# Order of the attention tails against the queued second-routing work, and the per-engine source-order edges around the scatter DMAs

A Trainium2 kernel in Tile, reviewed for correctness before it was run.

## The reference

~~~python
import numpy as np
import jax
import jax.numpy as jnp
def _softmax(x, axis=-1):
    return jax.nn.softmax(x, axis=axis)
def _gelu(x):
    return jax.nn.gelu(x, approximate=True)
def _silu(x):
    return jax.nn.silu(x)
def _sigmoid(x):
    return jax.nn.sigmoid(x)
def _layernorm(x, axis=-1, eps=1e-05):
    m = jnp.mean(x, axis=axis, keepdims=True)
    v = jnp.var(x, axis=axis, keepdims=True)
    return (x - m) / jnp.sqrt(v + eps)
def _scatter_add(tgt, idx, src, axis=0):
    return tgt.at[idx].add(src)
def _segment_sum(src, seg, n):
    return jax.ops.segment_sum(src, seg, n)
kernel_name = 'mk_macaron_d1_jaxref_r8_ae60fc'
def setup_inputs(seed: int=0):
    np.random.seed(seed)
    _w = jnp.asarray
    def _L0_attn_setup():
        import jax, jax.numpy as jnp
        import numpy as np
        DIM = 128
        DIM_HEAD = 16
        HEADS = 8
        EPS = 1e-05
        def rms_norm(x, gamma):
            n = jnp.sqrt(jnp.sum(x * x, axis=-1, keepdims=True))
            return gamma * (x / jnp.maximum(n, 1e-12)) * x.shape[-1] ** 0.5
        def second_taylor_expansion(x):
            d = x.shape[-1]
            x0 = jnp.ones(x.shape[:-1] + (1,), dtype=x.dtype)
            x2 = jnp.einsum('...i,...j->...ij', x, x) * 0.5 ** 0.5
            x2 = x2.reshape(x.shape[:-1] + (d * d,))
            return jnp.concatenate([x0, x, x2], axis=-1)
        key = jax.random.key(seed)
        ks = jax.random.split(key, 4)
        b, n = (4, 1024)
        dim_inner = DIM_HEAD * HEADS
        x = jax.random.normal(ks[0], (b, n, DIM), dtype=jnp.float32)
        gamma = jnp.ones((DIM,), dtype=jnp.float32)
        w_q = jax.random.normal(ks[1], (DIM, dim_inner), dtype=jnp.float32) * DIM ** (-0.5)
        w_kv = jax.random.normal(ks[2], (DIM, dim_inner * 2), dtype=jnp.float32) * DIM ** (-0.5)
        w_out = jax.random.normal(ks[3], (dim_inner, DIM), dtype=jnp.float32) * dim_inner ** (-0.5)
        return {'x': x, 'gamma': gamma, 'w_q': w_q, 'w_kv': w_kv, 'w_out': w_out}
    _L0_attn_in = _L0_attn_setup()
    def _L0_ffn_setup():
        import jax, jax.numpy as jnp
        import numpy as np
        D, H, O, E, TOPK = (128, 512, 128, 8, 2)
        B, L = (2, 256)
        ROUTE_SCALE = 1.0
        key = jax.random.key(seed)
        ks = jax.random.split(key, 7)
        gb = float(np.sqrt(6.0 / (E + D)))
        return {'x': jax.random.normal(ks[0], (B, L, D), dtype=jnp.float32), 'gate_w': jax.random.uniform(ks[1], (E, D), jnp.float32, -gb, gb), 'gate_b': jnp.zeros((E,), jnp.float32), 'w1': jax.random.normal(ks[2], (E, D, H), jnp.float32) * 0.02, 'b1': jnp.zeros((E, H), jnp.float32), 'w2': jax.random.normal(ks[3], (E, H, O), jnp.float32) * 0.02, 'b2': jnp.zeros((E, O), jnp.float32)}
    _L0_ffn_in = _L0_ffn_setup()
    _d = {'L0_attn_x': _L0_attn_in['x'], 'L0_attn_gamma': _L0_attn_in['gamma'], 'L0_attn_w_q': _L0_attn_in['w_q'], 'L0_attn_w_kv': _L0_attn_in['w_kv'], 'L0_attn_w_out': _L0_attn_in['w_out'], 'L0_ffn_gate_w': _L0_ffn_in['gate_w'], 'L0_ffn_gate_b': _L0_ffn_in['gate_b'], 'L0_ffn_w1': _L0_ffn_in['w1'], 'L0_ffn_b1': _L0_ffn_in['b1'], 'L0_ffn_w2': _L0_ffn_in['w2'], 'L0_ffn_b2': _L0_ffn_in['b2']}
    _x0 = _d['L0_attn_x']
    _d['L0_attn_x'] = jax.random.normal(jax.random.fold_in(jax.random.key(seed), 1), (8, 512, 128), dtype=_x0.dtype)
    del _x0
    return _d
def reference(L0_attn_x, L0_attn_gamma, L0_attn_w_q, L0_attn_w_kv, L0_attn_w_out, L0_ffn_gate_w, L0_ffn_gate_b, L0_ffn_w1, L0_ffn_b1, L0_ffn_w2, L0_ffn_b2):
    def _L0_attn_ref(x, gamma, w_q, w_kv, w_out):
        import jax, jax.numpy as jnp
        import numpy as np
        DIM = 128
        DIM_HEAD = 16
        HEADS = 8
        EPS = 1e-05
        def rms_norm(x, gamma):
            n = jnp.sqrt(jnp.sum(x * x, axis=-1, keepdims=True))
            return gamma * (x / jnp.maximum(n, 1e-12)) * x.shape[-1] ** 0.5
        def second_taylor_expansion(x):
            d = x.shape[-1]
            x0 = jnp.ones(x.shape[:-1] + (1,), dtype=x.dtype)
            x2 = jnp.einsum('...i,...j->...ij', x, x) * 0.5 ** 0.5
            x2 = x2.reshape(x.shape[:-1] + (d * d,))
            return jnp.concatenate([x0, x, x2], axis=-1)
        b, n, _ = x.shape
        h, dh = (HEADS, DIM_HEAD)
        normed = rms_norm(x, gamma)
        q = (normed @ w_q).reshape(b, n, h, dh).transpose(0, 2, 1, 3)
        kv = (normed @ w_kv).reshape(b, n, 2, h, dh).transpose(2, 0, 3, 1, 4)
        k, v = (kv[0], kv[1])
        q = q * dh ** (-0.5)
        q = second_taylor_expansion(q)
        k = second_taylor_expansion(k)
        kv_state = jnp.einsum('bhnd,bhne->bhde', k, v)
        k_sum = jnp.sum(k, axis=2)
        den = jnp.einsum('bhnd,bhd->bhn', q, k_sum)
        qk_inv = 1.0 / jnp.maximum(den, EPS)
        out = jnp.einsum('bhnd,bhde->bhne', q, kv_state) * qk_inv[..., None]
        out = out.transpose(0, 2, 1, 3).reshape(b, n, h * dh)
        return out @ w_out
    def _L0_ffn_ref(x, gate_w, gate_b, w1, b1, w2, b2):
        import jax, jax.numpy as jnp
        import numpy as np
        D, H, O, E, TOPK = (128, 512, 128, 8, 2)
        B, L = (2, 256)
        ROUTE_SCALE = 1.0
        Bb, Ll, Dd = x.shape
        N = Bb * Ll
        x_flat = x.reshape(N, Dd)
        logits = x_flat @ gate_w.T + gate_b
        probs = jax.nn.softmax(logits * ROUTE_SCALE, axis=-1)
        topk_vals, topk_idx = jax.lax.top_k(probs, TOPK)
        dense_gate = jnp.zeros((N, E), probs.dtype).at[jnp.arange(N)[:, None], topk_idx].set(topk_vals)
        h = jax.nn.relu(jnp.einsum('nd,edh->neh', x_flat, w1) + b1)
        y = jnp.einsum('neh,eho->neo', h, w2) + b2
        out_flat = jnp.einsum('ne,neo->no', dense_gate, y)
        return out_flat.reshape(Bb, Ll, O)
    x = L0_attn_x
    x = x + 0.5 * _L0_ffn_ref(_layernorm(x, axis=-1), L0_ffn_gate_w, L0_ffn_gate_b, L0_ffn_w1, L0_ffn_b1, L0_ffn_w2, L0_ffn_b2)
    x = x + _L0_attn_ref(_layernorm(x, axis=-1), L0_attn_gamma, L0_attn_w_q, L0_attn_w_kv, L0_attn_w_out)
    x = x + 0.5 * _L0_ffn_ref(_layernorm(x, axis=-1), L0_ffn_gate_w, L0_ffn_gate_b, L0_ffn_w1, L0_ffn_b1, L0_ffn_w2, L0_ffn_b2)
    return x
_drawn_inputs = setup_inputs
def setup_inputs(seed=0):
    import zlib
    import numpy as np
    out = dict(_drawn_inputs(seed))
    spreads = {'L0_attn_gamma': (1.0, 0.2),
     'L0_ffn_gate_b': (0.0, 0.8),
     'L0_ffn_b1': (0.0, 0.49),
     'L0_ffn_b2': (0.0, 0.1)}
    factors = {}
    for name, (base, spread) in spreads.items():
        noise = np.random.default_rng([zlib.crc32(name.encode()), seed]).standard_normal(out[name].shape)
        drawn = base * np.exp(spread * noise) if base else spread * noise
        out[name] = jnp.asarray(drawn.astype(out[name].dtype))
    for name, factor in factors.items():
        out[name] = (out[name] * factor).astype(out[name].dtype)
    return out
~~~

## The kernel before

This version deadlocked:

~~~text
DeadlockException: Deadlock detected!
Tile w2t_t1_0_4_6518 (needed by I-6519, InstDMACopy from kernel.py::407) is waiting for a slot of tag 'w2t' of pool 'work' (bufs=4); all of that tag's slots are held by w2t_t1_0_0_6358, w2t_t1_0_1_6382, w2t_t1_0_2_6411, w2t_t1_0_3_6453.
Tile py_t1_0_0_6473 (needed by I-6474, InstMatmult from kernel.py::434) is waiting for a slot of tag 'acc' of pool 'ps_acc' (bufs=2); all of that tag's slots are held by pav_a_6_4_6045, pav_a_7_4_6241.
If the tiles on a line above must be live at the same time, raise bufs= for their tag or give some of them another tag.
  line 698, in kernel: with tile.TileContext(nc) as tc:
~~~

~~~python
from contextlib import ExitStack
from itertools import chain
import concourse.bass as bass
import concourse.tile as tile
from concourse import mybir
from concourse.masks import make_identity
from concourse._compat import with_exitstack
F32 = mybir.dt.float32
I32 = mybir.dt.int32
AF = mybir.ActivationFunctionType
ALU = mybir.AluOpType
AX = mybir.AxisListType
PSUM = bass.MemoryType.PSUM
P = 128
HEADS = 8
DH = 16
SLOT = 32
NS = 4
E = 8
LN_EPS = 1e-5
NORM_MIN = 1e-12
DEN_MIN = 1e-5
RSQRT_SEED = float(0x5F3759DF)
N = 256
GROUPS = 2
STEPS = 8
@with_exitstack
def macaron_kernel(ctx: ExitStack, tc: tile.TileContext, x, gamma, w_q, w_kv, w_out, gate_wT, gate_b, w1, b1T, w2, b2, out):
    nc = tc.nc
    B, S, D = x.shape
    H = w1.shape[2]
    T = S // P
    NC = H // P
    GB = B // GROUPS
    GT = GB * T
    NT = (2 * GB * S + E * (N - 1)) // N
    CAP = GB * S + N
    Q = E * NC + 1
    ROWS = E * CAP + N
    const = ctx.enter_context(tc.tile_pool(name="const", bufs=1))
    prep = ctx.enter_context(tc.tile_pool(name="prep", bufs=2))
    work = ctx.enter_context(tc.tile_pool(name="work", bufs=2))
    small = ctx.enter_context(tc.tile_pool(name="small", bufs=3))
    ps_big = ctx.enter_context(tc.tile_pool(name="ps_big", bufs=2, space=PSUM))
    ps_acc = ctx.enter_context(tc.tile_pool(name="ps_acc", bufs=2, space=PSUM))
    ps_mis = ctx.enter_context(tc.tile_pool(name="ps_mis", bufs=2, space=PSUM))
    def psum_misc(name):
        return ps_mis.tile([P, S], F32, tag="mis", name=name)
    def row(t, b):
        return t[b].rearrange("(p t) d -> p t d", t=T)
    x_all = const.tile([P, B * T, D], F32, name="x_all")
    xs = [x_all[:, bass.ts(b, T), :] for b in range(B)]
    gwT = const.tile([P, E], F32, name="gwT")
    gb = const.tile([P, 1, E], F32, name="gb")
    b1s = const.tile([P, E, NC], F32, name="b1s")
    b2rows = const.tile([Q, D], F32, name="b2rows")
    gam = const.tile([P, 1], F32, name="gam")
    wq_raw = const.tile([P, HEADS * DH], F32, name="wq_raw")
    wkv_raw = const.tile([P, 2 * HEADS * DH], F32, name="wkv_raw")
    wo = const.tile([P, D], F32, name="wo")
    nc.sync.dma_start(xs[0], row(x, 0))
    nc.scalar.dma_start(gwT, gate_wT)
    nc.scalar.dma_start(gb[:, 0, :], gate_b.partition_broadcast(P))
    nc.scalar.dma_start(b1s, b1T)
    nc.gpsimd.memset(b2rows, 0.0)
    nc.scalar.dma_start(b2rows[0 : E * NC : NC, :], b2)
    for b in range(1, B):
        nc.sync.dma_start(xs[b], row(x, b))
    nc.sync.dma_start(gam, gamma.rearrange("(d one) -> d one", one=1))
    nc.sync.dma_start(wq_raw, w_q)
    nc.sync.dma_start(wkv_raw, w_kv)
    nc.sync.dma_start(wo, w_out)
    ident = const.tile([P, P], F32, name="ident")
    make_identity(nc, ident)
    all_ones = const.tile([P, P], F32, name="all_ones")
    nc.gpsimd.memset(all_ones, 1.0)
    below = const.tile([P, P], F32, name="below")
    nc.gpsimd.affine_select(out=below, in_=all_ones, compare_op=ALU.is_gt, fill=0.0, base=0, pattern=[[1, P]], channel_multiplier=-1)
    region = const.tile([P, 1, E], F32, name="region")
    for e in range(E):
        nc.gpsimd.memset(region[:, :, e : e + 1], float(e * CAP))
    iota_n = const.tile([P, NT], F32, name="iota_n")
    iota_i = const.tile([P, NT], I32, name="iota_i")
    nc.gpsimd.iota(iota_i, pattern=[[1, NT]], base=0, channel_multiplier=0)
    nc.vector.tensor_copy(iota_n, iota_i)
    before = const.tile([Q, Q], F32, name="before")
    qi = const.tile([Q, 3], I32, name="qi")
    qf = const.tile([Q, 3], F32, name="qf")
    nc.gpsimd.iota(qi[:, 0:1], pattern=[[0, 1]], base=0, channel_multiplier=1)
    nc.vector.tensor_scalar(qi[:, 1:2], qi[:, 0:1], NC.bit_length() - 1, None, ALU.arith_shift_right)
    nc.vector.tensor_scalar(qi[:, 2:3], qi[:, 0:1], NC - 1, None, ALU.bitwise_and)
    nc.vector.tensor_copy(qf, qi)
    lead = const.tile([Q, 1], F32, name="lead")
    nc.vector.tensor_scalar(lead, qf[:, 2:3], 0.0, None, ALU.is_equal)
    qe = const.tile([Q, Q], I32, name="qe")
    nc.gpsimd.iota(qe, pattern=[[1, Q]], base=0, channel_multiplier=0)
    nc.vector.tensor_scalar(qe, qe, NC.bit_length() - 1, None, ALU.arith_shift_right)
    nc.vector.tensor_copy(before, qe)
    nc.vector.tensor_scalar(before, before, qf[:, 1:2], lead, ALU.is_gt, ALU.mult)
    chunk_of = const.tile([Q, NC, NT], F32, name="chunk_of")
    for c in range(NC):
        nc.vector.tensor_scalar(chunk_of[:, c, :], iota_n[0:Q], 0.0, float(c), ALU.mult, ALU.add)
    nc.vector.tensor_scalar(chunk_of, chunk_of, qf[:, 2:3], None, ALU.is_equal)
    last = const.tile([Q, 1], F32, name="last")
    nc.vector.tensor_scalar(last, qf[:, 1:2], float(E), None, ALU.is_equal)
    spare = const.tile([Q, 1], F32, name="spare")
    nc.vector.tensor_scalar(spare, last, 4.0 * NT, None, ALU.mult)
    which = const.tile([Q, 3], F32, name="which")
    nc.vector.tensor_scalar(which[:, 0:1], qf[:, 1:2], lead, None, ALU.mult)
    nc.vector.scalar_tensor_tensor(which[:, 0:1], last, -float(E), which[:, 0:1], ALU.mult, ALU.add)
    nc.vector.tensor_scalar(which[:, 1:2], qf[:, 1:2], float(CAP), None, ALU.mult)
    nc.vector.tensor_copy(which[:, 2:3], lead)
    steps = const.tile([1, 2 * NT], F32, name="steps")
    nc.vector.memset(steps, 0.0)
    nc.vector.tensor_scalar(steps[:, NT : 2 * NT], iota_n[0:1], float(N), None, ALU.mult)
    b1T32 = const.tile([Q, P], F32, name="b1T32")
    def last_on(engine):
        return next(i for i in reversed(nc.cur_bb.bb.instructions) if i.engine == engine)
    def apart(key, i):
        tc.declare_no_dep(i.ins, group=key, reason="rows of their own")
        tc.add_to_no_dep_group(key, i.ins)
    dram = ctx.enter_context(tc.tile_pool(name="dram", bufs=1, space=bass.MemoryType.DRAM))
    xg = [[dram.tile([ROWS, D], F32, name=f"xg{i}_{g}") for g in range(GROUPS)] for i in range(2)]
    yg = [[dram.tile([NT * N, D], F32, name=f"yg{i}_{g}") for g in range(GROUPS)] for i in range(2)]
    choices = [const.tile([P, 2, B * T, E], F32, name=f"choices{i}") for i in range(2)]
    at = [const.tile([P, 2, B * T], F32, name=f"at{i}") for i in range(2)]
    rows = [const.tile([P, 2, B * T], I32, name=f"rows{i}") for i in range(2)]
    yrows = [const.tile([P, 2, B * T], I32, name=f"yrows{i}") for i in range(2)]
    gates = [const.tile([P, 2, B * T], F32, name=f"gates{i}") for i in range(2)]
    runs = {}
    for n in (1, 2):
        runs[n] = const.tile([P, E * n * T], F32, name=f"runs{n}")
        nc.gpsimd.memset(runs[n], 1.0)
        nc.gpsimd.memset(runs[n][:, 0 : E * n * T : n * T], 0.0)
    counts = [[[const.tile([P, E], F32, name=f"counts{i}_{g}_{b}") for b in range(GB + 1)] for g in range(GROUPS)] for i in range(2)]
    nil = const.tile([P, N // P, D], F32, name="nil")
    nc.gpsimd.memset(nil, 0.0)
    for i in range(2):
        for g in range(GROUPS):
            nc.gpsimd.memset(counts[i][g][0], 0.0)
            apart(f"scatter{i}_{g}", nc.scalar.dma_start(xg[i][g][E * CAP : E * CAP + N].rearrange("(p u) d -> p u d", p=P), nil))
    count4 = const.tile([P, NS], F32, name="count4")
    nc.gpsimd.memset(count4, 0.0)
    nc.gpsimd.affine_select(
        out=count4, in_=count4, compare_op=ALU.not_equal, fill=float(S), base=-DH, pattern=[[-SLOT, NS]], channel_multiplier=1
    )
    count = const.tile([P, 1], F32, name="count")
    nc.vector.tensor_reduce(count, count4, AX.X, ALU.add)
    order = const.tile([P, 1, E], F32, name="order")
    for e in range(E):
        nc.gpsimd.memset(order[:, :, e : e + 1], float(E - e))
    ones = const.tile([P, 1], F32, name="ones")
    nc.gpsimd.memset(ones, 1.0)
    vs = [const.tile([P, T, HEADS, SLOT], F32, name=f"v{i}") for i in range(3)]
    for v in vs:
        nc.gpsimd.memset(v, 0.0)
        nc.gpsimd.memset(v[:, :, :, DH : DH + 1], 1.0)
    gam_k = const.tile([P, 1], F32, name="gam_k")
    gam_q = const.tile([P, 1], F32, name="gam_q")
    wq = const.tile([P, 2, NS, 2, DH], F32, name="wq")
    wk = const.tile([P, HEADS * DH], F32, name="wk")
    wv = const.tile([P, HEADS * DH], F32, name="wv")
    wvs = const.tile([P, 2, NS, SLOT], F32, name="wvs")
    nc.gpsimd.memset(wq, 0.0)
    nc.gpsimd.memset(wvs, 0.0)
    def attention_weights():
        nc.vector.tensor_scalar(gam_k, gam, float(D) ** 0.5, None, ALU.mult)
        nc.vector.tensor_scalar(gam_q, gam_k, float(DH) ** -0.5, None, ALU.mult)
        nk = HEADS * DH
        raw_q = wq_raw.rearrange("p (s k d) -> p s k d", s=NS, k=2)
        raw_v = wkv_raw[:, nk : 2 * nk].rearrange("p (s k d) -> p s k d", s=NS, k=2)
        for k in range(2):
            nc.vector.tensor_scalar(wq[:, k, :, k, :], raw_q[:, :, k, :], gam_q, None, ALU.mult)
            nc.vector.tensor_scalar(wvs[:, k, :, 0:DH], raw_v[:, :, k, :], gam_k, None, ALU.mult)
        nc.vector.tensor_scalar(wk, wkv_raw[:, 0:nk], gam_k, None, ALU.mult)
        nc.vector.tensor_scalar(wv, wkv_raw[:, nk : 2 * nk], gam_k, None, ALU.mult)
    pb1 = psum_misc("pb1")
    nc.tensor.transpose(pb1[0 : E * NC, 0:P], b1s.rearrange("p e c -> p (e c)"), ident)
    nc.vector.memset(b1T32, 0.0)
    nc.vector.tensor_copy(b1T32[0 : E * NC, :], pb1[0 : E * NC, 0:P])
    def rsqrt(v, C, name):
        half = small.tile([P, C], I32, tag="rs_half", name=f"rh_{name}")
        nc.vector.tensor_scalar(half, v.bitcast(I32), 1, None, ALU.logical_shift_right)
        seed = small.tile([P, C], I32, tag="rs_seed", name=f"rs_{name}")
        nc.vector.tensor_scalar(seed, half, -1.0, RSQRT_SEED, ALU.mult, ALU.add)
        y = seed.bitcast(F32)
        for i in range(3):
            t = small.tile([P, C], F32, tag="rs_t", name=f"rt_{name}_{i}")
            nc.vector.scalar_tensor_tensor(t, y, -0.5, y, ALU.mult, ALU.mult)
            nc.vector.tensor_tensor(t, t, v, ALU.mult)
            nxt = small.tile([P, C], F32, tag=f"rs_y{i}", name=f"ry_{name}_{i}")
            nc.vector.scalar_tensor_tensor(nxt, t, 1.5, y, ALU.add, ALU.mult)
            y = nxt
        return y
    def normed(xt, C, rms, name):
        stats = small.tile([P, C, 6], F32, tag="stats", name=f"st_{name}")
        mv = small.tile([P, C, 2], F32, tag="mv", name=f"mv_{name}")
        for t in range(C):
            nc.vector.bn_stats(stats[:, t, :], xt[:, t, :])
            nc.vector.bn_aggr(mv[:, t, :], stats[:, t, :])
            if t % T == T - 1:
                yield
        mean, var = mv[:, :, 0], mv[:, :, 1]
        v = small.tile([P, C], F32, tag="veps", name=f"ve_{name}")
        nc.vector.tensor_scalar(v, var, LN_EPS, None, ALU.add)
        r = rsqrt(v, C, f"{name}l")
        if rms:
            n2 = small.tile([P, C], F32, tag="n2", name=f"n2_{name}")
            nc.vector.scalar_tensor_tensor(n2, r, float(D), r, ALU.mult, ALU.mult)
            nc.vector.tensor_tensor(n2, n2, var, ALU.mult)
            nc.vector.tensor_scalar(n2, n2, NORM_MIN * NORM_MIN, None, ALU.max)
            yield
            rn = rsqrt(n2, C, f"{name}r")
            both = small.tile([P, C], F32, tag="both", name=f"rb_{name}")
            nc.vector.tensor_tensor(both, r, rn, ALU.mult)
            r = both
        off = small.tile([P, C], F32, tag="off", name=f"off_{name}")
        nc.vector.scalar_tensor_tensor(off, mean, -1.0, r, ALU.mult, ALU.mult)
        yield
        xn = prep.tile([P, C, D], F32, tag=f"xn{C}" if rms else "xr", name=f"xn_{name}", bufs=2 if rms else 4)
        for t in range(C):
            nc.scalar.activation(xn[:, t, :], xt[:, t, :], AF.Identity, bias=off[:, t : t + 1], scale=r[:, t : t + 1])
            if t % 2 == 1:
                yield
        return xn
    def transposed(xn, b, name):
        pt = psum_misc(f"pt_{name}_{b}")
        for t in range(T):
            nc.tensor.transpose(pt[:, bass.ts(t, P)], xn[:, T * b + t, :], ident)
        xnT = prep.tile([P, S], F32, tag="xnT", name=f"xnT_{name}_{b}", bufs=3)
        nc.scalar.copy(xnT, pt)
        return xnT
    class Route:
        def __init__(self, b, n, second):
            self.b, self.n, self.s, self.name = b, n, int(second), f"f{int(second)}_{b}"
        def prep(self):
            name, b, n, s = self.name, self.b, self.n, self.s
            g, c = divmod(b, GB)
            count = counts[s][g]
            C = n * T
            cols = slice(b * T, b * T + C)
            xn = yield from normed(x_all[:, cols, :], C, False, name)
            xnT = []
            for i in range(n):
                xnT.append(transposed(xn, i, name))
                yield
            pl = psum_misc(f"pl_{name}")
            for i in range(n):
                for t in range(T):
                    nc.tensor.matmul(pl[:, bass.ts(i * T + t, E)], lhsT=xnT[i][:, bass.ts(t, P)], rhs=gwT, start=True, stop=True)
            def bc(a):
                return a.unsqueeze(2).to_broadcast([P, C, E])
            def new(tag, shape=(P, C, E)):
                return small.tile(list(shape), F32, tag=tag, name=f"{tag}_{name}")
            lg = new("lg")
            nc.vector.tensor_tensor(lg, pl[:, 0 : C * E].rearrange("p (t e) -> p t e", e=E), gb.to_broadcast([P, C, E]), ALU.add)
            m = new("m", (P, C))
            nc.vector.tensor_reduce(m, lg, AX.X, ALU.max)
            nc.vector.tensor_tensor(lg, lg, bc(m), ALU.subtract)
            ex = new("ex")
            yield
            nc.scalar.activation(ex, lg, AF.Exp)
            yield
            sm = new("sm", (P, C))
            nc.vector.tensor_reduce(sm, ex, AX.X, ALU.add)
            rs = new("rsm", (P, C))
            nc.vector.reciprocal(rs, sm)
            pr = new("pr")
            nc.vector.tensor_tensor(pr, ex, bc(rs), ALU.mult)
            chose, gate = choices[s][:, :, cols], gates[s][:, :, cols]
            def first_max(p, k):
                w = chose[:, k]
                nc.vector.tensor_reduce(gate[:, k], p, AX.X, ALU.max)
                nc.vector.tensor_tensor(w, p, bc(gate[:, k]), ALU.is_equal)
                nc.vector.tensor_tensor(w, w, order.to_broadcast([P, C, E]), ALU.mult)
                top = new(f"top{k}", (P, C))
                nc.vector.tensor_reduce(top, w, AX.X, ALU.max)
                nc.vector.tensor_tensor(w, w, bc(top), ALU.is_equal)
                return w
            one = first_max(pr, 0)
            yield
            rest = new("rest")
            nc.vector.scalar_tensor_tensor(
                rest.rearrange("p t e -> p (t e)"), one.rearrange("p t e -> p (t e)"), -2.0, pr.rearrange("p t e -> p (t e)"), ALU.mult, ALU.add
            )
            two = first_max(rest, 1)
            nc.vector.tensor_scalar(gate, gate, 0.5, None, ALU.mult)
            yield
            took = new("took", (P, E, C))
            nc.vector.tensor_tensor(took.rearrange("p e t -> p t e"), one, two, ALU.add)
            upto = new("upto", (P, E, C))
            nc.vector.tensor_tensor_scan(
                upto.rearrange("p e t -> p (e t)"), runs[n], took.rearrange("p e t -> p (e t)"), 0.0, ALU.mult, ALU.add
            )
            prior = new("prior", (P, E, C))
            nc.vector.tensor_tensor(prior, upto, took, ALU.subtract)
            nc.vector.tensor_tensor(count[c + n], count[c], upto[:, :, C - 1], ALU.add)
            yield
            pp = psum_misc(f"pp_{name}")[:, 0 : C * E]
            nc.tensor.matmul(pp, lhsT=below, rhs=took.rearrange("p e t -> p (e t)"), start=True, stop=False)
            nc.tensor.matmul(pp, lhsT=all_ones, rhs=prior.rearrange("p e t -> p (e t)"), start=False, stop=False)
            nc.tensor.matmul(pp, lhsT=all_ones, rhs=count[c].unsqueeze(2).to_broadcast([P, E, C]), start=False, stop=True)
            place = new("place")
            nc.vector.tensor_tensor(place, pp.rearrange("p (e t) -> p t e", e=E), region.to_broadcast([P, C, E]), ALU.add)
            both = new("sel", (P, 2, C, E))
            nc.vector.tensor_tensor(both, chose, place.unsqueeze(1).to_broadcast([P, 2, C, E]), ALU.mult)
            nc.vector.tensor_reduce(at[s][:, :, cols], both, AX.X, ALU.add)
            nc.vector.tensor_copy(rows[s][:, :, cols], at[s][:, :, cols])
            yield
            for t in range(C):
                for k in range(2):
                    i = nc.gpsimd.indirect_dma_start(
                        xg[s][g], bass.IndirectOffsetOnAxis(rows[s][:, k, b * T + t : b * T + t + 1], 0), xn[:, t, :], None
                    )
                    apart(f"scatter{s}_{g}", i)
                if t % 2 == 1:
                    yield
    class Tiles:
        def __init__(self, second, g):
            self.s, self.g = int(second), g
            self.name = f"t{self.s}_{g}"
            self.x, self.w, self.xT, self.h, self.yT = {}, {}, {}, {}, {}
        def plan(self):
            s, g, name = self.s, self.g, self.name
            count = counts[s][g][GB]
            crep = small.tile([P, Q], F32, tag="crep", name=f"crep_{name}")
            nc.vector.memset(crep, 0.0)
            nc.vector.tensor_copy(
                crep[:, 0 : E * NC].rearrange("p (e c) -> p e c", c=NC), count.unsqueeze(2).to_broadcast([P, E, NC])
            )
            pc = psum_misc(f"pc_{name}")
            nc.tensor.matmul(pc[:, 0:E], lhsT=all_ones, rhs=count, start=True, stop=True)
            c8 = small.tile([P, E], F32, tag="c8", name=f"c8_{name}")
            nc.vector.tensor_copy(c8, pc[:, 0:E])
            ends = prep.tile([1, E], I32, tag="ends", name=f"ends_{name}")
            nc.vector.tensor_tensor(ends, c8[0:1], region[0:1, 0, :], ALU.add)
            pn = psum_misc(f"pn_{name}")
            nc.tensor.matmul(pn[0:Q, 0:1], lhsT=crep, rhs=ones, start=True, stop=True)
            ni = small.tile([Q, 1], I32, tag="ni", name=f"ni_{name}")
            nc.vector.tensor_scalar(ni, pn[0:Q, 0:1], float(N - 1), None, ALU.add)
            nc.vector.tensor_scalar(ni, ni, N.bit_length() - 1, None, ALU.arith_shift_right)
            nt = small.tile([Q, 1], F32, tag="nt", name=f"nt_{name}")
            nc.vector.tensor_tensor(nt, ni, spare, ALU.add)
            for e in range(E):
                r = nc.sync.value_load(ends[0:1, e : e + 1], min_val=0, max_val=ROWS - N)
                i = nc.sync.dma_start(xg[s][g][bass.ds(r, N)].rearrange("(p u) d -> p u d", p=P), nil)
                apart(f"scatter{s}_{g}", i)
            yield
            px = psum_misc(f"px_{name}")
            nc.tensor.matmul(px[0:Q, 0:1], lhsT=before, rhs=nt, start=True, stop=True)
            lo = small.tile([Q, 1], F32, tag="lo", name=f"lo_{name}")
            nc.vector.tensor_copy(lo, px[0:Q, 0:1])
            hi = small.tile([Q, 1], F32, tag="hi", name=f"hi_{name}")
            nc.vector.tensor_tensor(hi, lo, nt, ALU.add)
            take = small.tile([Q, NT], F32, tag="take", name=f"take_{name}")
            nc.vector.tensor_scalar(take, iota_n[0:Q], lo, None, ALU.is_ge)
            nc.vector.scalar_tensor_tensor(take, iota_n[0:Q], hi, take, ALU.is_lt, ALU.mult)
            take4 = small.tile([Q, NC, NT], F32, tag="take4", name=f"take4_{name}")
            nc.vector.tensor_tensor(take4, chunk_of, take.unsqueeze(1).to_broadcast([Q, NC, NT]), ALU.mult)
            ev = small.tile([Q, 2], F32, tag="ev", name=f"ev_{name}")
            nc.vector.tensor_copy(ev[:, 0:1], which[:, 0:1])
            nc.vector.scalar_tensor_tensor(ev[:, 1:2], lo, -float(N), which[:, 1:2], ALU.mult, ALU.add)
            nc.vector.tensor_tensor(ev[:, 1:2], ev[:, 1:2], which[:, 2:3], ALU.mult)
            yield
            pe = psum_misc(f"pe_{name}")
            nc.tensor.matmul(pe[0:1, 0:NT], lhsT=ev[:, 0:1], rhs=take, start=True, stop=True)
            nc.tensor.matmul(pe[0:1, NT : 2 * NT], lhsT=ev[:, 1:2], rhs=take, start=True, stop=True)
            self.regs = prep.tile([1, 2 * NT], I32, tag="regs", name=f"regs_{name}")
            nc.vector.tensor_tensor(self.regs, pe[0:1, 0 : 2 * NT], steps, ALU.add)
            nc.vector.tensor_scalar(self.regs[:, NT:], self.regs[:, NT:], float(E * CAP), None, ALU.min)
            yield
            pb = psum_misc(f"pb_{name}")
            nc.tensor.matmul(pb[:, 0 : NC * NT], lhsT=b1T32, rhs=take4.rearrange("q c n -> q (c n)"), start=True, stop=True)
            nc.tensor.matmul(pb[:, NC * NT : (NC + 1) * NT], lhsT=b2rows, rhs=take, start=True, stop=True)
            self.bias = prep.tile([P, NC + 1, NT], F32, tag="bias", name=f"bias_{name}")
            nc.vector.tensor_copy(self.bias, pb[:, 0 : (NC + 1) * NT].rearrange("p (c n) -> p c n", n=NT))
            yield
            n8 = small.tile([P, E], I32, tag="n8", name=f"n8_{name}")
            nc.vector.tensor_scalar(n8, c8, float(N - 1), None, ALU.add)
            nc.vector.tensor_scalar(n8, n8, N.bit_length() - 1, None, ALU.arith_shift_right)
            t8 = small.tile([P, E], F32, tag="t8", name=f"t8_{name}")
            nc.vector.tensor_copy(t8, n8)
            upto = small.tile([P, E], F32, tag="upto", name=f"upto_{name}")
            nc.vector.tensor_tensor_scan(upto, t8, t8, 0.0, ALU.add, ALU.bypass)
            nc.vector.tensor_tensor(upto, upto, t8, ALU.subtract)
            shift = small.tile([P, E], F32, tag="shift", name=f"shift_{name}")
            nc.vector.scalar_tensor_tensor(shift, upto, float(N), region[:, 0, :], ALU.mult, ALU.subtract)
            yield
            cols = slice(g * GT, (g + 1) * GT)
            moved = work.tile([P, 2, GT, E], F32, tag="moved", name=f"moved_{name}", bufs=1)
            nc.vector.tensor_tensor(
                moved, choices[s][:, :, cols], shift.unsqueeze(1).unsqueeze(1).to_broadcast([P, 2, GT, E]), ALU.mult
            )
            by = small.tile([P, 2, GT], F32, tag="by", name=f"by_{name}")
            nc.vector.tensor_reduce(by, moved, AX.X, ALU.add)
            nc.vector.tensor_tensor(yrows[s][:, :, cols], by, at[s][:, :, cols], ALU.add)
            yield
        def load(self, j):
            name = f"{self.name}_{j}"
            e = nc.sync.value_load(self.regs[0:1, j : j + 1], min_val=0, max_val=E - 1)
            w1t = work.tile([P, H], F32, tag="w1t", name=f"w1t_{name}", bufs=4)
            nc.sync.dma_start(w1t, w1[bass.ds(e, 1)].rearrange("one p h -> p (one h)"))
            self.x[j] = work.tile([P, N // P, D], F32, tag="xt", name=f"xt_{name}", bufs=4)
            r = nc.sync.value_load(self.regs[0:1, NT + j : NT + j + 1], min_val=0, max_val=E * CAP)
            nc.sync.dma_start(self.x[j], xg[self.s][self.g][bass.ds(r, N)].rearrange("(p u) d -> p u d", p=P))
            w2t = work.tile([P, NC, D], F32, tag="w2t", name=f"w2t_{name}", bufs=4)
            nc.sync.dma_start(w2t, w2[bass.ds(e, 1)].rearrange("one (c p) o -> p (one c) o", p=P))
            self.w[j] = w1t, w2t
        def turn(self, j):
            name = f"{self.name}_{j}"
            pt = psum_misc(f"pt_{name}")
            for u in range(N // P):
                nc.tensor.transpose(pt[:, bass.ts(u, P)], self.x[j][:, u, :], ident)
            self.xT[j] = work.tile([P, N], F32, tag="xT", name=f"xT_{name}", bufs=3)
            nc.vector.tensor_copy(self.xT[j], pt[:, 0:N])
        def first(self, j):
            name = f"{self.name}_{j}"
            self.h[j] = []
            for c in range(NC):
                if c == 0:
                    ph = ps_big.tile([P, NC, N], F32, tag="big", name=f"ph_{name}")
                nc.tensor.matmul(ph[:, c], lhsT=self.w[j][0][:, bass.ts(c, P)], rhs=self.xT[j], start=True, stop=True)
                h = work.tile([P, N], F32, tag="h", name=f"h_{name}_{c}", bufs=10)
                bias = self.bias[:, c, j : j + 1]
                if c % 2 == 0:
                    nc.scalar.activation(h, ph[:, c], AF.Relu, bias=bias)
                else:
                    nc.vector.tensor_scalar(h, ph[:, c], bias, 0.0, ALU.add, ALU.max)
                self.h[j].append(h)
        def second(self, j):
            name = f"{self.name}_{j}"
            py = ps_acc.tile([P, N], F32, tag="acc", name=f"py_{name}")
            for c in range(NC):
                nc.tensor.matmul(py, lhsT=self.w[j][1][:, c, :], rhs=self.h[j][c], start=(c == 0), stop=(c == NC - 1))
            self.yT[j] = work.tile([P, N], F32, tag="yT", name=f"yT_{name}", bufs=3)
            nc.scalar.activation(self.yT[j], py, AF.Identity, bias=self.bias[:, NC, j : j + 1])
        def back(self, j):
            name = f"{self.name}_{j}"
            pb = psum_misc(f"py_{name}")
            for u in range(N // P):
                nc.tensor.transpose(pb[:, bass.ts(u, P)], self.yT[j][:, bass.ts(u, P)], ident)
            y = work.tile([P, N // P, D], F32, tag="y", name=f"y_{name}", bufs=3)
            nc.vector.tensor_copy(y.rearrange("p u d -> p (u d)"), pb[:, 0:N])
            nc.sync.dma_start(yg[self.s][self.g][bass.ts(j, N)].rearrange("(p u) d -> p u d", p=P), y)
    def tiles(groups, sides):
        seq = [(t, j) for t in groups for j in range(NT)]
        L = len(seq)
        going = []
        for n in range(-3, L + 1):
            if n + 3 < L and seq[n + 3][1] == 0:
                for s in going:
                    yield from s
                going = []
            for lag, stage in ((3, "load"), (2, "turn"), (1, "first"), (0, "second"), (-1, "back")):
                if 0 <= n + lag < L:
                    t, j = seq[n + lag]
                    getattr(t, stage)(j)
            if n >= 0 and n % NT == 0 and n < L:
                going += sides[n // NT]
            for _ in range(2):
                going = [s for s in going if next(s, going) is not going]
            yield
        for s in going:
            yield from s
    class Attention:
        def __init__(self, b):
            self.b, self.name = b, f"a_{b}"
        def prep(self):
            name = self.name
            xnT = transposed(self.xn, self.at, name)
            yield
            self.q = []
            for k in range(3):
                w = wk if k == 2 else wq[:, k].rearrange("p s k d -> p (s k d)")
                pq = psum_misc(f"pq_{name}_{k}")
                nc.tensor.matmul(pq, lhsT=w, rhs=xnT, start=True, stop=True)
                t = prep.tile([P, S], F32, tag=f"q{k}", name=f"q{k}_{name}")
                nc.scalar.copy(t, pq)
                self.q.append(t)
                if k == 1:
                    yield
            yield
            self.v = vs[self.b % 3]
            pv = psum_misc(f"pv_{name}")
            for t in range(T):
                nc.tensor.matmul(pv[:, bass.ts(t, P)], lhsT=xnT[:, bass.ts(t, P)], rhs=wv, start=True, stop=True)
            nc.vector.tensor_copy(
                self.v.rearrange("p t h s -> p (t h) s")[:, :, 0:DH], pv.rearrange("p (n d) -> p n d", d=DH)
            )
            xsum = small.tile([P, 1], F32, tag="xsum", name=f"xsum_{name}")
            nc.vector.tensor_reduce(xsum, xnT, AX.X, ALU.add)
            pc = psum_misc(f"pc_{name}")
            for k in range(2):
                nc.tensor.matmul(pc[:, k : k + 1], lhsT=wvs[:, k].rearrange("p s d -> p (s d)"), rhs=xsum, start=True, stop=True)
            self.sums = small.tile([P, 2], F32, tag="sums", name=f"sums_{name}")
            nc.vector.tensor_scalar(self.sums, pc[:, 0:2], count, None, ALU.add)
            self.late, self.av = [], {}
            self.o = work.tile([P, T, HEADS, DH], F32, tag="on", name=f"on_{name}")
            yield
        def step(self, i):
            k, t = divmod(i, T)
            name = f"{self.name}_{i}"
            pss = []
            for j in range(NS):
                if j % 2 == 0:
                    ps = ps_big.tile([P, 2, S], F32, tag="big", name=f"ps_{name}_{j}")
                    pss.append(ps)
                rows = bass.ts(j, SLOT)
                nc.tensor.matmul(ps[:, j % 2], lhsT=self.q[2][rows, bass.ts(t, P)], rhs=self.q[k][rows, :], start=True, stop=True)
            ws = []
            for j in range(2):
                w = work.tile([P, 2, S], F32, tag="w", name=f"w_{name}_{j}", bufs=6)
                if j == 1 and t == T - 1:
                    s1 = work.tile([P, 2, S], F32, tag="s1", name=f"s1_{name}")
                    nc.vector.tensor_scalar(s1, pss[j], 1.0, None, ALU.add)
                    nc.vector.tensor_tensor(w, s1, s1, ALU.mult)
                else:
                    nc.scalar.activation(w, pss[j], AF.Square, bias=ones)
                ws.append(w)
            if t == 0:
                self.av[k] = ps_acc.tile([P, S], F32, tag="acc", name=f"pav_{name}")
            self.run_late()
            def values():
                for j in range(NS):
                    nc.tensor.matmul(
                        self.av[k][bass.ts(j, SLOT), :], lhsT=self.v[:, t, 2 * j + k, :], rhs=ws[j // 2][:, j % 2], start=(t == 0), stop=(t == T - 1)
                    )
                if t == T - 1:
                    return lambda: self.divided(k)
            self.late.append(values)
        def run_late(self):
            self.late = [n for f in self.late if (n := f())]
        def divided(self, k):
            name = f"{self.name}_{k}"
            o = work.tile([P, S], F32, tag="o", name=f"o_{name}")
            nc.scalar.activation(o, self.av[k], AF.Identity, bias=self.sums[:, k : k + 1])
            pd = psum_misc(f"pd_{name}")
            for t in range(T):
                nc.tensor.transpose(pd[:, bass.ts(t, P)], o[:, bass.ts(t, P)], ident)
            pd = pd.rearrange("p (t s d) -> p t s d", t=T, s=NS)
            d = small.tile([P, T, NS], F32, tag="d", name=f"d_{name}")
            nc.vector.tensor_scalar(d, pd[:, :, :, DH], 2.0 * DEN_MIN, None, ALU.max)
            nc.vector.reciprocal(d, d)
            nc.vector.tensor_tensor(
                self.o.rearrange("p t (s k) d -> p t s k d", k=2)[:, :, :, k, :],
                pd[:, :, :, 0:DH],
                d.unsqueeze(3).to_broadcast([P, T, NS, DH]),
                ALU.mult,
            )
        def tail(self):
            self.run_late()
            yield
            self.run_late()
            yield
            pt = psum_misc(f"po_t_{self.name}")
            for t in range(T):
                nc.tensor.transpose(pt[:, bass.ts(t, P)], self.o[:, t].rearrange("p h d -> p (h d)"), ident)
            oT = work.tile([P, S], F32, tag="oT", name=f"oT_{self.name}")
            nc.scalar.copy(oT, pt)
            yield
            po = psum_misc(f"po_{self.name}")
            for t in range(T):
                nc.tensor.matmul(po[:, bass.ts(t, P)], lhsT=oT[:, bass.ts(t, P)], rhs=wo, start=True, stop=True)
            xt = xs[self.b].rearrange("p t d -> p (t d)")
            nc.vector.tensor_tensor(xt, po, xt, ALU.add)
            yield
    def gathered(b, s):
        y = work.tile([P, T, 2, D], F32, tag="yk", name=f"yk_{s}_{b}", bufs=3)
        for t in range(T):
            for k in range(2):
                nc.gpsimd.indirect_dma_start(
                    y[:, t, k], None, yg[s][b // GB], bass.IndirectOffsetOnAxis(yrows[s][:, k, b * T + t : b * T + t + 1], 0)
                )
        return y
    def combine(b, s, y):
        for t in range(T):
            for k in range(2):
                xt = xs[b][:, t, :]
                nc.vector.scalar_tensor_tensor(xt, y[:, t, k], gates[s][:, k, b * T + t : b * T + t + 1], xt, ALU.mult, ALU.add)
    def ready(group):
        ys = [gathered(u.b, 0) for u in group]
        for _ in range(3):
            yield
        for u, y in zip(group, ys):
            combine(u.b, 0, y)
            yield
        b, n = group[0].b, len(group)
        xn = yield from normed(x_all[:, b * T : (b + n) * T, :], n * T, True, f"a_{b}")
        for i, u in enumerate(group):
            u.xn, u.at = xn, i
        yield
    def done(b):
        y = gathered(b, 1)
        for _ in range(3):
            yield
        combine(b, 1, y)
        nc.sync.dma_start(row(out, b), xs[b])
        yield
    def all_of(*parts):
        for p in parts:
            for _ in p:
                pass
    def in_turn(parts):
        going, parts = [], list(parts)
        while going or parts:
            if parts:
                going.append(parts.pop(0))
            going = [g for g in going if next(g, going) is not going]
            yield
    units = [Attention(b) for b in range(B)]
    experts = [[Tiles(s, g) for g in range(GROUPS)] for s in (False, True)]
    attention_weights()
    all_of(in_turn(Route(b, 2, False).prep() for b in range(0, GB, 2)), experts[0][0].plan())
    all_of(
        tiles(
            experts[0],
            (
                [chain(in_turn(Route(b, 2, False).prep() for b in range(GB, B, 2)), experts[0][1].plan())],
                [chain(ready(units[0:1]), units[0].prep(), ready(units[1:2]))],
            ),
        )
    )
    routes = {1: 2, 3: 2, 5: 2}
    ending, streams = iter(()), []
    for b, unit in enumerate(units):
        if b % 2 == 0 and b + 2 < B:
            streams.append(ready(units[b + 2 : b + 4]))
        if b + 1 < B:
            streams.append(units[b + 1].prep())
        for i in range(STEPS):
            unit.step(i)
            next(ending, None)
            if i >= 1:
                for part in streams:
                    next(part, None)
        all_of(*streams)
        streams = []
        all_of(ending) if b in (1, 3, 5) else None
        ending = chain(ending, unit.tail())
        if b in routes:
            ending = chain(ending, Route(b + 1 - routes[b], routes[b], True).prep())
        if b == GB - 1:
            ending = chain(ending, experts[1][0].plan())
    all_of(
        tiles(
            experts[1],
            (
                [chain(ending, Route(B - 2, 2, True).prep(), experts[1][1].plan())],
                [done(b) for b in range(GB)],
            ),
        ),
        in_turn(done(b) for b in range(GB, B)),
    )
    last = {}
    for i in list(nc.cur_bb.bb.instructions):
        if i.engine in last:
            tc.add_manual_dep(
                i, last[i.engine].name, mybir.DependencyInfo(mybir.DependencyClass.NoSync, mybir.DependencyReason.DATA), reason="order of the source"
            )
        last[i.engine] = i
def kernel(
    L0_attn_x,
    L0_attn_gamma,
    L0_attn_w_q,
    L0_attn_w_kv,
    L0_attn_w_out,
    L0_ffn_gate_w,
    L0_ffn_gate_b,
    L0_ffn_w1,
    L0_ffn_b1,
    L0_ffn_w2,
    L0_ffn_b2,
):
    import numpy as np
    import concourse.bacc as bacc
    from concourse.bass_utils import run_bass_kernel_spmd
    b1 = np.asarray(L0_ffn_b1)
    ins = {
        "x": L0_attn_x,
        "gamma": L0_attn_gamma,
        "w_q": L0_attn_w_q,
        "w_kv": L0_attn_w_kv,
        "w_out": L0_attn_w_out,
        "gate_wT": np.asarray(L0_ffn_gate_w).T,
        "gate_b": L0_ffn_gate_b,
        "w1": L0_ffn_w1,
        "b1T": b1.reshape(b1.shape[0], -1, P).transpose(2, 0, 1),
        "w2": L0_ffn_w2,
        "b2": L0_ffn_b2,
    }
    nc = bacc.Bacc("TRN2", target_bir_lowering=False, num_devices=1)
    arrays, args = {}, []
    for name, a in ins.items():
        a = np.ascontiguousarray(a)
        arrays[f"in_{name}_dram"] = a
        args.append(nc.dram_tensor(f"in_{name}_dram", a.shape, mybir.dt.from_np(a.dtype), kind="ExternalInput").ap())
    args.append(nc.dram_tensor("out_0_dram", arrays["in_x_dram"].shape, F32, kind="ExternalOutput").ap())
    with tile.TileContext(nc) as tc:
        macaron_kernel(tc, *args)
    r = run_bass_kernel_spmd(nc, [arrays], core_ids=[0])
    return r.results[0]["out_0_dram"]
~~~

## The change

The change drains each attention unit's last value matmuls and its division before the queued routing work, so the two `acc` PSUM slots are free when the second expert pass starts. Each `unit.tail()` now goes in front of what is left in `ending`. The last unit runs its two late steps at once, and pending routing is still flushed at b = 1, 3, 5 before the new route is queued. The per-engine source-order chain is kept, but DMAs that write rows of their own hang only on the last ordinary instruction of their engine.

~~~diff
--- before.py
+++ after.py
@@ -113,13 +113,13 @@
     steps = const.tile([1, 2 * NT], F32, name="steps")
     nc.vector.memset(steps, 0.0)
     nc.vector.tensor_scalar(steps[:, NT : 2 * NT], iota_n[0:1], float(N), None, ALU.mult)
     b1T32 = const.tile([Q, P], F32, name="b1T32")
-    def last_on(engine):
-        return next(i for i in reversed(nc.cur_bb.bb.instructions) if i.engine == engine)
+    alone = set()
     def apart(key, i):
         tc.declare_no_dep(i.ins, group=key, reason="rows of their own")
         tc.add_to_no_dep_group(key, i.ins)
+        alone.add(i.ins.name)
     dram = ctx.enter_context(tc.tile_pool(name="dram", bufs=1, space=bass.MemoryType.DRAM))
     xg = [[dram.tile([ROWS, D], F32, name=f"xg{i}_{g}") for g in range(GROUPS)] for i in range(2)]
     yg = [[dram.tile([NT * N, D], F32, name=f"yg{i}_{g}") for g in range(GROUPS)] for i in range(2)]
     choices = [const.tile([P, 2, B * T, E], F32, name=f"choices{i}") for i in range(2)]
@@ -634,10 +634,16 @@
                 for part in streams:
                     next(part, None)
         all_of(*streams)
         streams = []
-        all_of(ending) if b in (1, 3, 5) else None
-        ending = chain(ending, unit.tail())
+        if b in routes:
+            all_of(ending)
+            ending = iter(())
+        part = unit.tail()
+        if b == B - 1:
+            next(part)
+            next(part)
+        ending = chain(part, ending)
         if b in routes:
             ending = chain(ending, Route(b + 1 - routes[b], routes[b], True).prep())
         if b == GB - 1:
             ending = chain(ending, experts[1][0].plan())
@@ -650,15 +656,18 @@
             ),
         ),
         in_turn(done(b) for b in range(GB, B)),
     )
-    last = {}
+    last, fixed = {}, {}
     for i in list(nc.cur_bb.bb.instructions):
-        if i.engine in last:
+        before_it = (fixed if i.name in alone else last).get(i.engine)
+        if before_it is not None:
             tc.add_manual_dep(
-                i, last[i.engine].name, mybir.DependencyInfo(mybir.DependencyClass.NoSync, mybir.DependencyReason.DATA), reason="order of the source"
+                i, before_it, mybir.DependencyInfo(mybir.DependencyClass.NoSync, mybir.DependencyReason.DATA), reason="order of the source"
             )
-        last[i.engine] = i
+        last[i.engine] = i.name
+        if i.name not in alone:
+            fixed[i.engine] = i.name
 def kernel(
     L0_attn_x,
     L0_attn_gamma,
     L0_attn_w_q,
~~~

## The check

The check is the build for the chip, then a run in the instruction-level simulator with its race detector on. The run must end, and the outputs must be finite and agree with the reference within bounds. The ways it can end:

A. it passes
B. a data race: two accesses to the same memory (SBUF, PSUM or DRAM) that nothing orders, a PSUM bank conflict among them
C. a semaphore race: a wait that different increments can meet, or an increment or clear that is not ordered with a wait and can change what the wait sees
D. deadlock or hang: instructions wait on each other for ever, whether the build finds the cycle, the simulator stops, or the run times out
E. NaN or inf turns up in an output or on the way
F. wrong values: finite, but they differ from the reference by more than the check allows
G. a read of memory that was never written or still holds another tile's data, or an access out of bounds
H. the build refuses the kernel: no space, an operand or instruction that the hardware rules do not allow, or a check of the builder such as low-precision accumulation
I. the chip stops the program with an error

## The review, before the run

With every engine chained in source order, the build can deadlock only if a tile's first write needs a slot whose last access comes later in a way that closes a cycle. The slots are therefore counted in source order.

**`acc` (2 slots).** `av[k]` is first written by `values()` one step after its `tile()` call and last read in `divided`.
- Unit b's `av[1]` is finished by the first two `next(ending)` calls of unit b+1, because `chain(part, ending)` puts the tail first.
- At step 1 of unit b+1, `v0` takes the second slot and `divided` frees the first straight afterwards. At step 5, `divided(0)` precedes the first write of `av[1]`. The peak is 2.
- Unit 7 has no successor. The two `next(part)` calls emit its last values and its division before `tiles(experts[1], ...)`, so `py_t1_0_0` finds both slots free. This closes the reported cycle.
- In the tiles, `py` is written and read inside `second`, so one is live.

**Other PSUM.** `mis` tiles are always written and read between two yields, so one is live. `big` holds two per `step` and one per `first`. The total is 4+2+2 banks.

**Tiles pipeline.** At `load(n+3)`, `w2t` holds n to n+3, which is 4 of 4. `h` peaks at 8 of 10, and `xT` and `yT` at 2 of 3. `regs` and `bias` hold 2 of 2 while group 1 is planned.

**Suspended routes.** A route now waits while tails run.
- `xnT` holds at most two for the route and one for `Attention.prep`, 3 of 3.
- `rs_y2` holds one for the route and two for an RMS `normed`, 3 of 3.
- `w` holds 4 of 6 and `on` 1 of 2.
- Each route is chained behind what is left in `ending`, which keeps two routes from overlapping.

**`yk` (3 slots), doubtful.** `[done(b) for b in range(GB)]` starts four gathers in one pass, so the fourth waits for `combine(0, ...)`, emitted three passes later. GpSimd stalls there. Vector's path to `combine(0)` uses only gathers already issued and tile work whose scatters were emitted by the flush at n = 20. Nothing it needs follows the stalled gather on GpSimd, so there is a wait but no cycle. The later `in_turn` group peaks at 3.

**Data order.** `Route(0)`, `Route(2)` and `Route(4)` each follow both of their tails. `Route(6)` follows the rest of `tail(7)` through `chain(ending, Route(B - 2, 2, True).prep(), ...)`. `counts[1][0][4]` is written before `plan`, and the b = 5 flush completes that plan before loading starts. `vs[b % 3]` is rewritten only after the old unit's last values.

**Edges.** An ordinary instruction depends on `last`, and a DMA in `alone` on `fixed`. After 16 consecutive scatters, the next gather is tied only to the sixteenth, so the others may slide past it. They keep their data dependencies on `rows` and `xn`. The `xg` loads must still wait for every group member, and that rests on Tile's no-dep groups, which the diff leaves as they were. On the sync engine a `value_load` separates the padding DMAs, so register order is unchanged. `last_on` had no caller.

**Scatter overlap.** The rows really are disjoint. Counts reach at most 2048 per expert and group, and the 256 padding rows end within `CAP` = 2304. Token rows are unique by rank, and the spare region starts at `E * CAP`.

**Uninitialised reads.** NT is 6136 // 256 = 23, enough for every partial tile. A partial tile reads at most 255 rows past the count, inside the padding. Spare tiles are clamped to the zeroed region.

**Numerics.** `((1+s)^2 + 1)` is twice the Taylor kernel, and the denominator floor is doubled to match. The half gate and the biases agree with the reference.

The place that deserves the least trust is the set of unordered scatters in the `apart` groups, followed by the four `yk` gathers.

Chances: A 64%, B 10%, C 3%, D 12%, E 1%, F 4%, G 2%, H 3%, I 1%.

Forecast: A

## The result

The version passed the check.

## Why

The earlier run names the cycle, and the trip counts show how the change removes it.

**The old cycle.** `Route.prep` with C = 8 yields 19 times and `tail` four times.
- During unit 6, the eight `next(ending, None)` calls gave four to unit 5's tail and four to `Route(4)`. `ending = chain(ending, unit.tail())` then put unit 6's tail behind the 15 remaining route yields.
- Unit 7's eight calls reached yield 12, so neither tail 6 nor tail 7 had been emitted when `tiles(experts[1], ...)` began.
- In code order, `second(0)` at n = 0 comes first, because `going += sides[n // NT]` stands below the stage loop. The last value matmuls and `divided` of units 6 and 7 come later.
- The waiter is therefore `py_t1_0_0`. The holders are `pav_a_6_4_6045` and `pav_a_7_4_6241`. The order edges keep their releasing matmuls behind the waiting one on TensorE.
- `load(4)` at n = 1 comes after `second(0)`, which is the last reader of the first `w2t`. The `w2t` line is thus a consequence.

**The new order.** `ending = chain(part, ending)` gives each tail but unit 7's the next unit's first four calls. Unit 6's slot is freed at step 1 of unit 7. For unit 7, the first `next(part)` emits the last values and the second emits `divided`, so both slots are free at `py_t1_0_0`.

By the same count, `py` needs one slot only. The swap alone, or the two calls alone, would leave one free. Neither variant was run.

**The flush.** `all_of(ending)` at b = 5 also emits `experts[1][0].plan()`. Without it, units 4 to 7 would give `Route(2)` 16 of 19 yields. `load(0)` would then read `self.regs`, which `__init__` never sets. Not run.

**Data order.** `Route(6)` follows tail 7 through `chain(ending, Route(B - 2, 2, True).prep(), ...)`, and tail 6 was emitted during unit 7. If a route were emitted before its tail, it would normalise `x_all` without the attention sum, and the values would be wrong.

**`yk`.** Four `done` gathers start in one pass over three slots. The fourth waits for `combine(0, ...)`, emitted three passes later on VectorE. The tile stages in between issue nothing on GpSimd, so the wait ends. A GpSimd step emitted behind the fourth gather, on which VectorE work ahead of `combine(0, ...)` depended, would close a cycle.

**Accumulation.** The four value matmuls of a step write different 32-partition ranges through `self.av[k][bass.ts(j, SLOT), :]`. The Trainium skill's page "PSUM — Partial Sum Buffer" says such groups in one bank are independent.

**Scatters.** A DMA in `alone` hangs on `fixed`, while the next ordinary instruction hangs on `last`. The rows are disjoint: an expert holds at most 2048 rows per group, and 256 padding rows end at or before `CAP` = 2304.

**Not settled.** Both halves of the change arrived together. No run shows whether the looser edges were needed, or what the old edges between group members did. The pass shows no reported race. Nothing printed says how the detector treats members of a no-dep group, so the disjoint rows rest on the arithmetic.

## On a chip

The Trainium skill's page "ScalarE: Activation LUTs" reports measured errors of up to 165 ULP for `Exp` over [1,2), and `nc.scalar.activation(ex, lg, AF.Exp)` feeds the `is_equal` choice of experts, so a near tie could route differently from the reference. How close the inputs come to such a tie is not shown. The unordered row scatters rest on the disjoint-row arithmetic in the code; no chip run is shown.

## The review in hindsight

The forecast was right. The deciding step was the `acc` count in source order: unit b's `av[1]` is finished by the first two `next(ending)` calls of unit b+1, and the peak is two. The review also took the `yk` stall seriously and closed it by asking what VectorE needed from GpSimd behind the waiting gather.

One claim is right but leaves a point out. The review says that the two `next(part)` calls let `py_t1_0_0` find both slots free and adds "This closes the reported cycle." Both statements are true. The review leaves out that `py`, which it counted as one live tile, needs only one slot. Counting the old code's 19 route yields would have shown that the cycle needed both tails deferred at once.

The flush at b = 5 was credited with completing the plan, which is right. The review did not count how far the route would have come without it, which is 16 of 19 yields.

## What to carry to other kernels

When generators are interleaved into a source order that is then enforced per engine, count the yields of each queued generator against the `next` calls it receives. Check whether work that releases a slot is emitted after a first write that needs the slot; if it is, check that neither that work nor anything it depends on stands behind the waiting write. If a deadlock message lists two tags, place both waiters in code order, because one may only be a consequence of the other.
